# Expert weight preparation on the Pool queue: fp16 high halves loaded by casting DMAs instead of being computed from the staged fp32 copy

A Trainium2 kernel in raw Bass, reviewed for correctness before it was run.

## The reference

~~~python
import numpy as np
import jax
import jax.numpy as jnp
def _softmax(x, axis=-1):
    return jax.nn.softmax(x, axis=axis)
def _gelu(x):
    return jax.nn.gelu(x, approximate=True)
def _silu(x):
    return jax.nn.silu(x)
def _sigmoid(x):
    return jax.nn.sigmoid(x)
def _layernorm(x, axis=-1, eps=1e-05):
    m = jnp.mean(x, axis=axis, keepdims=True)
    v = jnp.var(x, axis=axis, keepdims=True)
    return (x - m) / jnp.sqrt(v + eps)
def _scatter_add(tgt, idx, src, axis=0):
    return tgt.at[idx].add(src)
def _segment_sum(src, seg, n):
    return jax.ops.segment_sum(src, seg, n)
kernel_name = 'mk_adaln_ffn_d2_seqx_r4_dd36db'
def setup_inputs(seed: int=0):
    np.random.seed(seed)
    _w = jnp.asarray
    def _rec_inputs():
        import jax
        import jax.numpy as jnp
        _rk = jax.random.key(seed)
        x = -1.528e-05 + 0.9999 * jax.random.normal(jax.random.fold_in(_rk, 1), (32, 64, 256), jnp.float32)
        _lenS = 64 - jax.random.randint(jax.random.fold_in(_rk, 7), (32,), 0, max(1, 64 // 4) + 1, jnp.int32)
        _lenS2 = 64 - jax.random.randint(jax.random.fold_in(_rk, 8), (32,), 0, max(1, 64 // 4) + 1, jnp.int32)
        cond_1024 = -0.00608245 + 1.00131 * jax.random.normal(jax.random.fold_in(_rk, 11), (32, 256), jnp.float32)
        return (x, cond_1024)
    x, cond_1024 = _rec_inputs()
    def _L0_cond_setup():
        import jax, jax.numpy as jnp
        import numpy as np
        LATENT = 256
        key = jax.random.key(seed)
        k1, k2, k3, k4 = jax.random.split(key, 4)
        B, T, D = (64, 128, LATENT)
        h_t = jax.random.normal(k1, (B, D), dtype=jnp.float32)
        z = jax.random.normal(k2, (B, T, D), dtype=jnp.float32)
        bound = 1.0 / np.sqrt(2 * D)
        W = jax.random.uniform(k3, (D, 2 * D), minval=-bound, maxval=bound, dtype=jnp.float32)
        b = jax.random.uniform(k4, (D,), minval=-bound, maxval=bound, dtype=jnp.float32)
        alpha = jnp.full((D,), 0.1, dtype=jnp.float32)
        return {'h_t': h_t, 'z': z, 'W': W, 'b': b, 'alpha': alpha}
    _L0_cond_all = _L0_cond_setup()
    _L0_cond_in = {k: v for k, v in _L0_cond_all.items() if k in ('W', 'b', 'alpha')}
    del _L0_cond_all
    def _L0_ffn_setup():
        import jax, jax.numpy as jnp
        import numpy as np
        E, K, H, F, R = (8, 2, 256, 512, 64)
        B, S = (2, 512)
        key = jax.random.key(seed)
        k0, k1, k2, k3, k4 = jax.random.split(key, 5)
        return {'hidden_states': jax.random.normal(k0, (B, S, H), dtype=jnp.float32), 'W_A': jax.random.normal(k1, (E, R, H), dtype=jnp.float32) * 0.02, 'W_B': jax.random.normal(k2, (E, F, R), dtype=jnp.float32) * 0.02, 'W_up': jax.random.normal(k3, (E, F, H), dtype=jnp.float32) * 0.02, 'W_down': jax.random.normal(k4, (E, H, F), dtype=jnp.float32) * 0.02}
    _L0_ffn_all = _L0_ffn_setup()
    _L0_ffn_in = {k: v for k, v in _L0_ffn_all.items() if k in ('W_A', 'W_B', 'W_up', 'W_down')}
    del _L0_ffn_all
    def _L1_cond_setup():
        import jax, jax.numpy as jnp
        import numpy as np
        N, T, D, H = (128, 128, 256, 256)
        key = jax.random.key(seed)
        k1, k2, k3, k4 = jax.random.split(key, 4)
        x = jax.random.normal(k1, (N, T, D), dtype=jnp.float32)
        h0 = jax.random.normal(k2, (N, H), dtype=jnp.float32)
        Wx = jax.random.normal(k3, (D, H), dtype=jnp.float32) / np.sqrt(D)
        Wh = jax.random.normal(k4, (H, H), dtype=jnp.float32) / np.sqrt(H)
        b = jnp.zeros((H,), dtype=jnp.float32)
        return {'x': x, 'h0': h0, 'Wx': Wx, 'Wh': Wh, 'b': b}
    _L1_cond_all = _L1_cond_setup()
    _L1_cond_in = {k: v for k, v in _L1_cond_all.items() if k in ('Wx', 'Wh', 'b')}
    del _L1_cond_all
    def _L1_ffn_setup():
        import jax, jax.numpy as jnp
        import numpy as np
        EMBED_DIM = 256
        HIDDEN = 4 * EMBED_DIM
        BATCH, SEQ = (4, 1024)
        EPS = 1e-05
        def _quant_weight(w):
            s = jnp.clip(jnp.mean(jnp.abs(w)), EPS, None)
            wq = jnp.clip(jnp.round(w / s), -1.0, 1.0) * s
            return w + jax.lax.stop_gradient(wq - w)
        def _quant_act(x):
            scale = 127.0 / jnp.clip(jnp.max(jnp.abs(x), axis=-1, keepdims=True), EPS, None)
            xq = jnp.clip(jnp.round(x * scale), -128.0, 127.0) / scale
            return x + jax.lax.stop_gradient(xq - x)
        def _bitlinear(x, w):
            return jnp.einsum('bsi,oi->bso', _quant_act(x), _quant_weight(w))
        key = jax.random.key(seed)
        k1, k2, k3 = jax.random.split(key, 3)
        x = jax.random.normal(k1, (BATCH, SEQ, EMBED_DIM), dtype=jnp.float32)
        w1 = jax.random.normal(k2, (HIDDEN, EMBED_DIM), dtype=jnp.float32) * (1.0 / np.sqrt(EMBED_DIM))
        w2 = jax.random.normal(k3, (EMBED_DIM, HIDDEN), dtype=jnp.float32) * (1.0 / np.sqrt(HIDDEN))
        return {'x': x, 'w1': w1, 'w2': w2}
    _L1_ffn_all = _L1_ffn_setup()
    _L1_ffn_in = {k: v for k, v in _L1_ffn_all.items() if k in ('w1', 'w2')}
    del _L1_ffn_all
    return {'x': x, 'cond_1024': cond_1024, 'L0_cond_W': _L0_cond_in['W'], 'L0_cond_b': _L0_cond_in['b'], 'L0_cond_alpha': _L0_cond_in['alpha'], 'L0_ffn_W_A': _L0_ffn_in['W_A'], 'L0_ffn_W_B': _L0_ffn_in['W_B'], 'L0_ffn_W_up': _L0_ffn_in['W_up'], 'L0_ffn_W_down': _L0_ffn_in['W_down'], 'L1_cond_Wx': _L1_cond_in['Wx'], 'L1_cond_Wh': _L1_cond_in['Wh'], 'L1_cond_b': _L1_cond_in['b'], 'L1_ffn_w1': _L1_ffn_in['w1'], 'L1_ffn_w2': _L1_ffn_in['w2']}
def reference(x, cond_1024, L0_cond_W, L0_cond_b, L0_cond_alpha, L0_ffn_W_A, L0_ffn_W_B, L0_ffn_W_up, L0_ffn_W_down, L1_cond_Wx, L1_cond_Wh, L1_cond_b, L1_ffn_w1, L1_ffn_w2):
    import jax
    import jax.numpy as jnp
    def _L0_cond_ref(h_t, z, W, b, alpha):
        import jax, jax.numpy as jnp
        import numpy as np
        LATENT = 256
        D = h_t.shape[-1]
        Wh = W[:, :D]
        Wz = W[:, D:]
        leak = 1.0 - alpha
        def step(h, z_t):
            gate = jax.nn.sigmoid(h @ Wh.T + z_t @ Wz.T + b)
            h_new = jnp.tanh(h * leak + gate * z_t)
            return (h_new, h_new)
        _, hs = jax.lax.scan(step, h_t, jnp.swapaxes(z, 0, 1))
        return jnp.swapaxes(hs, 0, 1)
    def _L0_ffn_ref(hidden_states, W_A, W_B, W_up, W_down):
        import jax, jax.numpy as jnp
        import numpy as np
        E, K, H, F, R = (8, 2, 256, 512, 64)
        B, S = (2, 512)
        orig_shape = hidden_states.shape
        x = hidden_states.reshape(-1, orig_shape[-1])
        num_experts = W_A.shape[0]
        gate_hidden = jnp.einsum('nh,erh->ner', x, W_A)
        scores = jnp.sqrt(jnp.sum(gate_hidden * gate_hidden, axis=-1))
        topk_scores, topk_idx = jax.lax.top_k(scores, K)
        topk_w = jax.nn.softmax(topk_scores, axis=-1)
        w_full = jnp.sum(jax.nn.one_hot(topk_idx, num_experts, dtype=topk_w.dtype) * topk_w[..., None], axis=1)
        g = jnp.einsum('ner,efr->nef', gate_hidden, W_B)
        up = jnp.einsum('nh,efh->nef', x, W_up)
        y = jnp.einsum('nef,ehf->neh', jax.nn.silu(g) * up, W_down)
        out = jnp.einsum('neh,ne->nh', y, w_full)
        return out.reshape(orig_shape)
    def _L1_cond_ref(x, h0, Wx, Wh, b):
        import jax, jax.numpy as jnp
        import numpy as np
        N, T, D, H = (128, 128, 256, 256)
        xW = jnp.einsum('ntd,dh->nth', x, Wx) + b
        def step(h_prev, xw_t):
            h_next = jnp.tanh(xw_t + h_prev @ Wh)
            return (h_next, h_next)
        _, hs = jax.lax.scan(step, h0, jnp.swapaxes(xW, 0, 1))
        return jnp.swapaxes(hs, 0, 1)
    def _L1_ffn_ref(x, w1, w2):
        import jax, jax.numpy as jnp
        import numpy as np
        EMBED_DIM = 256
        HIDDEN = 4 * EMBED_DIM
        BATCH, SEQ = (4, 1024)
        EPS = 1e-05
        def _quant_weight(w):
            s = jnp.clip(jnp.mean(jnp.abs(w)), EPS, None)
            wq = jnp.clip(jnp.round(w / s), -1.0, 1.0) * s
            return w + jax.lax.stop_gradient(wq - w)
        def _quant_act(x):
            scale = 127.0 / jnp.clip(jnp.max(jnp.abs(x), axis=-1, keepdims=True), EPS, None)
            xq = jnp.clip(jnp.round(x * scale), -128.0, 127.0) / scale
            return x + jax.lax.stop_gradient(xq - x)
        def _bitlinear(x, w):
            return jnp.einsum('bsi,oi->bso', _quant_act(x), _quant_weight(w))
        h = jax.nn.gelu(_bitlinear(x, w1), approximate=False)
        return _bitlinear(h, w2)
    x = x + _L0_ffn_ref(_L0_cond_ref(cond_1024, x, L0_cond_W, L0_cond_b, L0_cond_alpha), L0_ffn_W_A, L0_ffn_W_B, L0_ffn_W_up, L0_ffn_W_down)
    x = x + _L1_ffn_ref(_L1_cond_ref(x, cond_1024, L1_cond_Wx, L1_cond_Wh, L1_cond_b), L1_ffn_w1, L1_ffn_w2)
    return x
_drawn_inputs = setup_inputs
def setup_inputs(seed=0):
    import zlib
    import numpy as np
    out = dict(_drawn_inputs(seed))
    spreads = {'L0_cond_alpha': (0.10000000149011612, 0.6), 'L1_cond_b': (0.0, 2.0)}
    factors = {'cond_1024': 2.678,
     'L0_cond_W': 8.0,
     'L0_cond_b': 8.0,
     'L0_ffn_W_A': 8.0,
     'L0_ffn_W_B': 8.0,
     'L0_ffn_W_up': 8.0,
     'L0_ffn_W_down': 8.0,
     'L1_cond_Wh': 5.788}
    for name, (base, spread) in spreads.items():
        noise = np.random.default_rng([zlib.crc32(name.encode()), seed]).standard_normal(out[name].shape)
        drawn = base * np.exp(spread * noise) if base else spread * noise
        out[name] = jnp.asarray(drawn.astype(out[name].dtype))
    for name, factor in factors.items():
        out[name] = (out[name] * factor).astype(out[name].dtype)
    return out
~~~

## The kernel before

This version passed the check below.

Parts that the change does not touch are left out, as marked.

~~~python
import numpy as np
import concourse.bass as bass
from concourse import mybir
from contextlib import ExitStack
F32 = mybir.dt.float32
F16 = mybir.dt.float16
I32 = mybir.dt.int32
ALU = mybir.AluOpType
ACT = mybir.ActivationFunctionType
AXX = mybir.AxisListType.X
P = 128
BATCH, STEPS, D = 32, 64, 256
KT = D // P
E, R, F = 8, 64, 512
FT = F // P
HID = 4 * D
HT = HID // P
NTOK = BATCH * STEPS
TILES = NTOK // P
SPT = P // BATCH
STILES = 2 * NTOK // P + E - 1
BIG = 3.0e38
EPS = 1e-5
ROUND = 1536.0
def live(t, count=TILES):
    return not isinstance(t, int) or 0 <= t < count
def later(n):
    return not isinstance(n, int) or n >= 1
def adaln_ffn(nc, x_fm, x_tm, h0_fm, w0, biases, alpha, wa, wb, wup, wdn, w1c, w1, w2, out):
    hs_dram = nc.dram_tensor("hs_rows", (NTOK, 2 * D), F16, kind="Internal").ap()
    ga_dram = nc.dram_tensor("gate_rows", (NTOK * E, 2 * R), F16, kind="Internal").ap()
    y_dram = nc.dram_tensor("y_rows", (STILES * P, D), F32, kind="Internal").ap()
    ctx = ExitStack()
    with ctx:
        def sb(name, shape, dt=F32):
            return ctx.enter_context(nc.sbuf_tensor(name, shape, dt))
        def sem(name):
            return ctx.enter_context(nc.semaphore(name))
# ... lines 39 to 56 left out
        leak = sb("leak", [P, KT, BATCH])
        stage = [sb(f"stage{i}", [P, 4096]) for i in range(2)]
        rows = stage[1][:, :].rearrange("p (t d) -> p t d", t=TILES)
        wa_s = sb("wa_s", [P, 2, KT, E * R], F16)
        wb_s = sb("wb_s", [P, 2, E, F], F16)
        wup_s = sb("wup_s", [P, 2, KT, E, F], F16)
        wdn_s = sb("wdn_s", [P, 2, FT, E, D], F16)
        w1_q = sb("w1_q", [P, KT, HID], F16)
        w2_q = sb("w2_q", [P, HT, D], F16)
# ... lines 66 to 83 left out
        best = sb("best", [P, 2, TILES])
        pick = sb("pick", [P, 2, E, TILES])
        both = sb("both", [P, E, TILES], F16)
        total = sb("total", [P, E, TILES])
        cum = sb("cum", [P, E, TILES])
        count = sb("count", [P, E])
        count_i = sb("count_i", [P, E], I32)
        ntile_i = sb("ntile_i", [P, E], I32)
        ntile = sb("ntile", [P, E])
        tile_end = sb("tile_end", [P, E])
        shift = sb("shift", [P, E])
        slots = sb("slots", [P, E, TILES])
        slot = sb("slot", [P, 2, TILES])
        slot_i = sb("slot_i", [P, 2, TILES], I32)
        slot_hi_i = sb("slot_hi_i", [P, 2, TILES], I32)
        slot_lo_i = sb("slot_lo_i", [P, 2, TILES], I32)
        slot_hi = sb("slot_hi", [P, 2, TILES], F16)
        slot_lo = sb("slot_lo", [P, 2, TILES], F16)
        le = sq[:, 0:STILES * E].rearrange("p (j e) -> p j e", e=E)
        near = sb("near", [P, STILES + 3])
        word = sb("word", [P, STILES])
        word_i = sb("word_i", [P, STILES], I32)
        row_of_slot = sb("row_of_slot", [P, STILES, 2], I32)
        root = sb("root", [P, 2, TILES])
        root_q = sb("root_q", [P, 2, TILES])
        diff = sb("diff", [P, TILES])
        mixw = sb("mixw", [P, 2, TILES])
        idx = [sb(f"idx{i}", [P, 2], I32) for i in range(2)]
        xs = [sb(f"xs{i}", [P, 2 * D], F16) for i in range(2)]
        xt = [sb(f"xt{i}", [P, 2, KT, P], F16) for i in range(2)]
        gs = [sb(f"gs{i}", [P, 2 * R], F16) for i in range(2)]
        gh_s = [sb(f"gh_s{i}", [P, P], F16) for i in range(2)]
        terms = sb("terms", [P, 2, SPT, KT, BATCH, 2])
        silu, act = (terms[:, c].rearrange("p s k b a -> p (s k b a)") for c in range(2))
        free_w = wrec[:, :, :, :].rearrange("p m k d -> p (m k d)")
        act_s = free_w[:, 0:F].bitcast(F16).rearrange("p (a f) -> p a f", a=2)
        act_t = free_w[:, F:2 * F].bitcast(F16).rearrange("p (a k t) -> p a k t", a=2, k=FT)
        xa = free_w[:, 2 * F:2 * F + D]
        x1_s = free_w[:, 2 * F + D:2 * F + 2 * D].bitcast(F16).rearrange("p (a d) -> p a d", a=2)
        x1t = free_w[:, 2 * F + 2 * D:2 * F + 3 * D].bitcast(F16).rearrange("p (a k t) -> p a k t", a=2, k=KT)
        peak = sb("peak", [P, 4])
        deq1 = [sb(f"deq1{i}", [P, 1]) for i in range(2)]
        peak2 = sb("peak2", [P, 4])
        quant2 = [sb(f"quant2{i}", [P, 1]) for i in range(2)]
        deq2 = sb("deq2", [P, TILES])
        c_round = sb("c_round", [P, 1])
        c_inv127 = sb("c_inv127", [P, 1])
        n_w = 2 * F + 3 * D
        xq = free_w[:, n_w:n_w + D // 2].bitcast(F16)
        xqt = free_w[:, n_w + D // 2:n_w + D].bitcast(F16).rearrange("p (k t) -> p k t", k=KT)
        free = z[:, :, :].rearrange("p k t -> p (k t)")
        n_oh, n_at = TILES * P // 2, TILES * STILES
        oh = [free[:, c * n_oh:(c + 1) * n_oh].bitcast(F16).rearrange("p (t s) -> p t s", s=P) for c in range(2)]
        at_tile = free[:, 2 * n_oh:2 * n_oh + n_at].bitcast(F16).rearrange("p (c t j) -> p c t j", c=2, t=TILES)
        id_tile = free[:, 2 * n_oh + n_at:2 * n_oh + 2 * n_at].bitcast(F16
                       ).rearrange("p (c t j) -> p c t j", c=2, t=TILES)
        free_hi = z_hi[:, :, :].rearrange("p k t -> p (k t)").bitcast(F32)
        hid = [free_hi[:, c * HID:(c + 1) * HID] for c in range(2)]
        free_lo = z_lo[:, :, :].rearrange("p k t -> p (k t)").bitcast(F32)
        hq = free[:, 3 * n_oh + n_oh // 2:4 * n_oh].bitcast(F16)
        hqt = free[:, 2 * n_oh:2 * n_oh + n_oh // 2].bitcast(F16).rearrange("p (k t) -> p k t", k=HT)
        y_sb, ya, yb, out_sb = ([free_lo[:, (2 * b + c) * D:(2 * b + c + 1) * D] for c in range(2)]
                                for b in range(4))
        def squares_of(t):
            return silu if isinstance(t, int) and t == TILES - 1 else sq
        bank = [ctx.enter_context(nc.psum_tensor(f"bank{i}", [P, 512], F32)) for i in range(8)]
        def fm(b, n=KT):
            return bank[b][:, 0:n * P].rearrange("p (k t) -> p k t", k=n)
        def fm16(b, n):
            return bank[b][:, 0:n * P // 2].bitcast(F16).rearrange("p (k t) -> p k t", k=n)
        s_round = sem("s_round")
        s_const = sem("s_const")
        s_in = sem("s_in")
        s_bias = sem("s_bias")
        s_wrec = [sem(f"s_wrec{i}") for i in range(2)]
        s_zfirst = sem("s_zfirst")
        s_z = [sem(f"s_z{i}") for i in range(4)]
        s_rows = sem("s_rows")
        s_stage = [sem(f"s_stage{i}") for i in range(2)]
        s_restage = [sem(f"s_restage{i}") for i in range(2)]
        s_w0 = sem("s_w0")
        s_wz = sem("s_wz")
        s_pool = sem("s_pool")
        s_zs = sem("s_zs")
        s_wa = sem("s_wa")
        s_wts = sem("s_wts")
        s_prep = sem("s_prep")
        s_h0 = sem("s_h0")
        pre_ready = sem("pre_ready")
        z_ready = sem("z_ready")
        gate_ready = sem("gate_ready")
        v_ready = sem("v_ready")
        hi_ready = sem("hi_ready")
        h_ready = sem("h_ready")
        lo_ready = sem("lo_ready")
        hl_done = sem("hl_done")
        rows_t = sem("rows_t")
        rows_out = sem("rows_out")
        rows_st = [sem(f"rows_st{i}") for i in range(2)]
        gate_mm = sem("gate_mm")
        ga_hi_r = sem("ga_hi_r")
        ga_lo_r = sem("ga_lo_r")
        ga_st = [sem(f"ga_st{i}") for i in range(2)]
        sq_done = sem("sq_done")
        score_done = sem("score_done")
        s_both = sem("s_both")
        s_rank = sem("s_rank")
        s_top = sem("s_top")
        s_root = sem("s_root")
        s_diff = sem("s_diff")
        s_mix = sem("s_mix")
        s_oh = sem("s_oh")
        s_inv = sem("s_inv")
        s_at = sem("s_at")
        s_id = sem("s_id")
        s_route = sem("s_route")
        s_word = sem("s_word")
        idx_ready = sem("idx_ready")
        gathered = [sem(f"gathered{i}") for i in range(2)]
        gathered_g = [sem(f"gathered_g{i}") for i in range(2)]
        xt_mm = sem("xt_mm")
        xt_ready = sem("xt_ready")
        gh_mm = sem("gh_mm")
        gh_ready = sem("gh_ready")
        g_mm = sem("g_mm")
        u_mm = sem("u_mm")
        silu_r = sem("silu_r")
        act_r = sem("act_r")
        act_hi_r = sem("act_hi_r")
        act_lo_r = sem("act_lo_r")
        at_mm = sem("at_mm")
        at_hi_r = sem("at_hi_r")
        at_lo_r = sem("at_lo_r")
        y_mm = sem("y_mm")
        y_out = sem("y_out")
        y_st = [sem(f"y_st{i}") for i in range(2)]
        s_wsum = sem("s_wsum")
        s_thr = sem("s_thr")
        s_wmean = sem("s_wmean")
        s_wq = sem("s_wq")
        c_gath = [sem(f"c_gath{i}") for i in range(2)]
        c_xa = sem("c_xa")
        x1_ready = sem("x1_ready")
        x1_hi_r = sem("x1_hi_r")
        x1_split = sem("x1_split")
        x1t_mm = sem("x1t_mm")
        x1t_ready = sem("x1t_ready")
        pre2 = sem("pre2")
        h2_ready = sem("h2_ready")
        lo2 = sem("lo2")
        htm_mm = sem("htm_mm")
        in_peak, in_floor, in_scale = (sem(f"in_{x}") for x in ("peak", "floor", "scale"))
        hid_half, hid_peak = (sem(f"hid_{x}") for x in ("half", "peak"))
        gs_ready = sem("gs_ready")
        xq_ready = sem("xq_ready")
        xqt_mm = sem("xqt_mm")
        xqt_ready = sem("xqt_ready")
        up_mm = sem("up_mm")
        gelu_done = sem("gelu_done")
        qs_ready = sem("qs_ready")
        hq_ready = sem("hq_ready")
        hqt_mm = sem("hqt_mm")
        hqt_ready = sem("hqt_ready")
        down_mm = sem("down_mm")
        out_ready = sem("out_ready")
        out_st = [sem(f"out_st{i}") for i in range(2)]
        s_h0b = sem("s_h0b")
        waited = sem("waited")
        waited_dve = sem("waited_dve")
        block = ctx.enter_context(nc.Block())
        UPE = E * F
        staged = [[(stage[0][:, 0:KT * E * R].rearrange("p (k n) -> p k n", k=KT), wa.rearrange("(k p) n -> p k n", p=P))],
                  [(stage[1][0:R, :], wb), (stage[1][R:P, :], wb)]]
        staged += [[(stage[k][:, 0:UPE], wup[k * P:(k + 1) * P, :])] for k in range(KT)]
        staged += [[(stage[k][:, :].rearrange("p (k n) -> p k n", k=2),
                     wdn[2 * k * P:(2 * k + 2) * P, :].rearrange("(k p) n -> p k n", p=P))] for k in range(2)]
        wst = [stage[0][:, c * KT * HID:(c + 1) * KT * HID] for c in range(2)]
        wq = [w1_q[:, :, :].rearrange("p k n -> p (k n)"), w2_q[:, :, :].rearrange("p k n -> p (k n)")]
        @block.sync
        def _(sp):
            def load_z(a, b, done):
                sp.dma_start(z[:, :, a:b], x_fm[:, a:b].rearrange("(k p) t -> p k t", p=P)).then_inc(done, 16)
            load_z(0, P, s_zfirst)
            for m in (1, 0):
                sp.dma_start(wrec[:, m], w0[m].rearrange("(k p) n -> p k n", p=P)).then_inc(s_wrec[m], 16)
            sp.dma_start(h0[:, :, :], h0_fm.rearrange("(k p) b -> p k b", p=P)).then_inc(s_in, 16)
            zq = NTOK // 4
            load_z(P, zq, s_z[0])
            for n in range(2):
                for dst, src in staged[n]:
                    sp.dma_start(dst, src).then_inc(s_stage[n], 16)
            for c in range(1, 4):
                load_z(c * zq, (c + 1) * zq, s_z[c])
            sp.dma_start(wrec[:, 2:4], w1c.rearrange("m (k p) n -> p m k n", p=P)).then_inc(s_rows, 16)
            def store_rows(tile, par):
                sp.wait_ge(rows_out, tile + 1)
                sp.dma_start(hs_dram[bass.ds(tile * P, P), :], hs_out[par][:, :]).then_inc(rows_st[par], 16)
            def store_gates(tile, par):
                sp.wait_ge(ga_lo_r, 2 * tile + 2)
                sp.dma_start(ga_dram[bass.ds(tile * P * E, P * E), :].rearrange("(p e) c -> p (e c)", e=E),
                             ga_s[par][:, :, :, :].rearrange("p e a r -> p (e a r)")).then_inc(ga_st[par], 16)
            store_rows(0, 0)
            with sp.Fori(0, (TILES - 2) // 2) as i:
                store_rows(2 * i + 1, 1)
                store_gates(2 * i, 0)
                store_rows(2 * i + 2, 0)
                store_gates(2 * i + 1, 1)
            store_rows(TILES - 1, 1)
            store_gates(TILES - 2, 0)
            store_gates(TILES - 1, 1)
            def store_y(j, par):
                sp.wait_ge(y_out, j + 1)
                sp.dma_start(y_dram[bass.ds(j * P, P), :], y_sb[par][:, :]).then_inc(y_st[par], 16)
            with sp.Fori(0, STILES // 2) as i:
                store_y(2 * i, 0)
                store_y(2 * i + 1, 1)
            store_y(STILES - 1, 0)
            def store_out(tile, par):
                sp.wait_ge(out_ready, tile + 1)
                sp.dma_start(out[bass.ds(tile * P, P), :], out_sb[par][:, :]).then_inc(out_st[par], 16)
            with sp.Fori(0, TILES // 2) as i:
                store_out(2 * i, 0)
                store_out(2 * i + 1, 1)
            sp.wait_ge(out_st[0], 16 * TILES // 2)
            sp.wait_ge(out_st[1], 16 * TILES // 2)
        @block.gpsimd
        def _(pool):
            own = [0]
            def then_wait(ins):
                own[0] += 1
                ins.then_inc(s_pool, 1)
                pool.wait_ge(s_pool, own[0])
            zq = TILES // 4
            def high(hi, src):
                return pool.tensor_scalar(hi, src, 1.0, 0.0, ALU.mult, ALU.add)
            def load_staged(n):
                for dst, src in staged[n]:
                    pool.dma_start(dst, src).then_inc(s_restage[n % 2], 16)
            def split_z(tile):
                cols = slice(tile * P, (tile + 1) * P)
                then_wait(high(z_hi[:, :, cols], z[:, :, cols]))
                pool.tensor_tensor(z_lo[:, :, cols], z[:, :, cols], z_hi[:, :, cols], ALU.subtract).then_inc(s_zs, 1)
            pool.memset(ident[:, :], 0.0).then_inc(s_pool, 1)
            pool.memset(before[:, :], 1.0).then_inc(s_pool, 1)
            pool.memset(ones[:, :], 1.0)
            own[0] = 2
            pool.wait_ge(s_pool, 2)
            pool.affine_select(out=ident[:, :], in_=ident[:, :], compare_op=ALU.not_equal, fill=1.0,
                               base=0, pattern=[[-1, P]], channel_multiplier=1)
            pool.affine_select(out=before[:, :], in_=before[:, :], compare_op=ALU.is_ge, fill=0.0,
                               base=-1, pattern=[[1, P]], channel_multiplier=-1).then_inc(s_const, 1)
            for tile in range(2):
                pool.wait_ge((s_zfirst, s_z[0])[tile], 16)
                split_z(tile)
            def split(hi, lo, src):
                then_wait(high(hi, src))
                return pool.tensor_tensor(lo, src, hi, ALU.subtract)
            pool.wait_ge(s_stage[0], 16)
            then_wait(split(wa_s[:, 0], wa_s[:, 1], stage[0][:, 0:KT * E * R].rearrange("p (k n) -> p k n", k=KT)))
            pool.sem_inc(s_wa, 1)
            load_staged(2)
            for tile in range(2, TILES):
                if tile % zq == 0:
                    pool.wait_ge(s_z[tile // zq], 16)
                split_z(tile)
            pool.wait_ge(s_stage[1], 32)
            then_wait(split(wb_s[:, 0], wb_s[:, 1], stage[1][:, :].rearrange("p (e f) -> p e f", e=E)))
            load_staged(3)
            for k in range(KT):
                pool.wait_ge(s_restage[k], 16)
                src = stage[k][:, 0:UPE].rearrange("p (e f) -> p e f", e=E)
                then_wait(split(wup_s[:, 0, k], wup_s[:, 1, k], src))
                load_staged(4 + k)
            for k in range(2):
                pool.wait_ge(s_restage[k], 32)
                src = stage[k][:, :].rearrange("p (k e f) -> p k e f", k=2, e=E)
                for t in range(2):
                    then_wait(split(wdn_s[:, 0, 2 * k + t], wdn_s[:, 1, 2 * k + t], src[:, t]))
            pool.sem_inc(s_wts, 1)
            pool.dma_start(stage[0][:, 0:KT * HID].rearrange("p (k n) -> p k n", k=KT),
                           w1.rearrange("(k p) n -> p k n", p=P)).then_inc(s_restage[0], 16)
            pool.dma_start(stage[0][:, KT * HID:2 * KT * HID].rearrange("p (k n) -> p k n", k=HT),
                           w2.rearrange("(k p) n -> p k n", p=P)).then_inc(s_restage[0], 16)
            pool.dma_start(rows, x_tm.rearrange("(t p) d -> p t d", p=P)).then_inc(s_restage[1], 16)
            pool.iota(iota_slot[:, :], pattern=[[1, P]], base=0, channel_multiplier=0,
                      allow_small_or_imprecise_dtypes=True)
            pool.iota(iota_tile[:, :], pattern=[[1, STILES]], base=0, channel_multiplier=0,
                      allow_small_or_imprecise_dtypes=True)
            pool.iota(iota_tile_e[:, :, :], pattern=[[1, STILES], [0, E]], base=0, channel_multiplier=0,
                      allow_small_or_imprecise_dtypes=True)
            pool.iota(token_id[:, :], pattern=[[P, TILES]], base=0, channel_multiplier=1,
                      allow_small_or_imprecise_dtypes=True)
            pool.iota(rev_e[:, :, :], pattern=[[-1, E], [0, TILES]], base=E, channel_multiplier=0,
                      allow_small_or_imprecise_dtypes=True)
            pool.memset(onesf[:, :], 1.0).then_inc(s_const, 1)
            pool.wait_ge(s_rows, 16)
            for m in (2, 3):
                then_wait(split(wrec_hi[:, m], wrec_lo[:, m], wrec[:, m]))
            for c in range(2):
                pool.wait_ge(s_at, c + 1)
                pool.tensor_tensor(id_tile[:, c], at_tile[:, c],
                                   token_id[:, :].unsqueeze(2).broadcast_to([P, TILES, STILES]), ALU.mult
                                   ).then_inc(s_id, 1)
            pool.wait_ge(s_route, 1)
            pool.wait_ge(rows_st[0], 16 * TILES // 2)
            pool.wait_ge(rows_st[1], 16 * TILES // 2)
            pool.wait_ge(ga_st[0], 16 * TILES // 2)
            pool.wait_ge(ga_st[1], 16 * TILES // 2)
            def gather_h(j, par):
                if live(j - 2, STILES):
                    pool.wait_ge(xt_mm, j - 1)
                    pool.wait_ge(gh_mm, j - 1)
                pool.tensor_copy(idx[par][:, 0:2], row_of_slot[:, bass.ds(j, 1), :].rearrange("p a c -> p (a c)")
                                 ).then_inc(idx_ready, 1)
                pool.wait_ge(idx_ready, j + 1)
                pool.sem_inc(waited, 1)
                pool.indirect_dma_start(out=xs[par][:, :], out_offset=None, in_=hs_dram,
                                        in_offset=bass.IndirectOffsetOnAxis(ap=idx[par][:, 0:1], axis=0)
                                        ).then_inc(gathered[par], 16)
                pool.indirect_dma_start(out=gs[par][:, :], out_offset=None, in_=ga_dram,
                                        in_offset=bass.IndirectOffsetOnAxis(ap=idx[par][:, 1:2], axis=0)
                                        ).then_inc(gathered_g[par], 16)
            gather_h(0, 0)
            gather_h(1, 1)
            with pool.Fori(1, STILES // 2) as i:
                gather_h(2 * i, 0)
                gather_h(2 * i + 1, 1)
            gather_h(STILES - 1, 0)
            pool.wait_ge(y_st[0], 16 * ((STILES + 1) // 2))
            pool.wait_ge(y_st[1], 16 * (STILES // 2))
            def gather_y(t, par):
                if live(t - 2):
                    pool.wait_ge(x1_ready, t - 1)
                pool.tensor_copy(idx[par][:, 0:2], slot_i[:, :, bass.ds(t, 1)].rearrange("p c a -> p (c a)")
                                 ).then_inc(idx_ready, 1)
                pool.wait_ge(idx_ready, t + STILES + 1)
                pool.sem_inc(waited, 1)
                for c, dst in enumerate((ya[par], yb[par])):
                    pool.indirect_dma_start(out=dst[:, :], out_offset=None, in_=y_dram,
                                            in_offset=bass.IndirectOffsetOnAxis(ap=idx[par][:, c:c + 1], axis=0)
                                            ).then_inc(c_gath[par], 16)
            def split_x1(t):
                pool.wait_ge(x1_hi_r, t + 1)
                pool.sem_inc(waited, 1)
                row = rows[:, bass.ds(t, 1), :].rearrange("p a d -> p (a d)")
                pool.tensor_tensor(x1_s[:, 1, :], row, x1_s[:, 0, :], ALU.subtract).then_inc(x1_split, 1)
            def quantise_hidden(t, par):
                pool.wait_ge(qs_ready, t + 1)
                if live(t - 1):
                    pool.wait_ge(hqt_mm, t)
                pool.sem_inc(waited, 1)
                pool.tensor_scalar(hq[:, :], hid[par][:, :], quant2[par][:, :], ROUND, ALU.mult, ALU.add
                                   ).then_inc(hq_ready, 1)
            def tanh_tile(k, par):
                if live(k - 3):
                    quantise_hidden(k - 3, 1 - par)
                if live(k + 2):
                    split_x1(k + 2)
                if live(k + 4):
                    gather_y(k + 4, par)
            gather_y(0, 0)
            gather_y(1, 1)
            gather_y(2, 0)
# ... lines 447 to 625 left out
        def _(pe):
# ... lines 627 to 636 left out
            def recur(par, s, m, lo_sem, n):
# ... lines 638 to 648 left out
                for ft in range(KT):
                    fcols = slice(ft * P, (ft + 1) * P)
                    for kt in range(KT):
                        ins = mm(fm(par)[:, ft, cols], wrec_hi[:, m, kt, fcols], h_lo[pp][:, kt, pcols],
                                 start=False, stop=True, skip_group_check=True)
                return ins
            def z_project(t, par, ft):
                tc = bass.ds(t * P, P)
# ... lines 657 to 666 left out
            def gates_of(t, par, first, end):
# ... lines 668 to 672 left out
                for n, (kt, a, b) in list(enumerate(todo))[first:end]:
                    h = (h_hi, h_lo)[a][par]
                    ins = mm(o, h[:, kt, :], wa_s[:, b, kt, :], start=n == 0, stop=n == 5)
                if end == 6:
                    ins.then_inc(gate_mm, 1)
# ... lines 678 to 724 left out
            def experts():
                packed = pe.snap(word_reg, min_val=0, max_val=E ** 4 - 1)
                found = {}
                def expert(c):
                    if c not in found:
                        found[c] = pe.snap((packed >> 3 * (c + 1)) & (E - 1), min_val=0, max_val=E - 1)
                    return found[c]
                return expert
            parts = ((0, 0), (0, 1), (1, 0))
            def w_slice(w, part, kt, e):
                return w[:, part, kt, bass.ds(e, 1), :].rearrange("p a n -> p (a n)")
            def transposed_h(j, par):
                pe.wait_ge(gathered[par], 8 * (j - par) + 16)
# ... lines 738 to 747 left out
            def gate_product(j, par, e):
# ... lines 749 to 751 left out
                for part in range(2):
                    ins = mm(bank[2][:, :], gh_s[par][:, :],
                             wb_s[:, part, bass.ds(e, 1), :].rearrange("p a n -> p (a n)"), start=part == 0, stop=part == 1)
                ins.then_inc(g_mm, 1)
            def up(j, par, kt, e):
# ... lines 757 to 760 left out
                for n, (a, b) in enumerate(parts):
                    ins = mm(bank[4 + par][:, :], xt[par][:, b, kt, :], w_slice(wup_s, a, kt, e),
                             start=kt == 0 and n == 0, stop=kt == KT - 1 and n == 2)
                if kt == KT - 1:
# ... lines 765 to 776 left out
            def down(j, e):
# ... lines 778 to 783 left out
                for n, (ft, a, b) in enumerate(todo):
                    if n == 2 * FT:
                        pe.wait_ge(at_lo_r, j + 1)
                    ins = mm(bank[6][:, 0:D], act_t[:, a, ft, :], w_slice(wdn_s, b, ft, e),
                             start=n == 0, stop=n == len(todo) - 1)
                ins.then_inc(y_mm, 1)
# ... lines 790 to 930 left out
        def _(dve):
# ... lines 932 to 937 left out
            def by_token(x):
                return x.rearrange("p e t -> p t e")
            ve.memset(c_round[:, :], ROUND).then_inc(s_round, 1)
            ve.memset(c_inv127[:, :], 1.0 / 127.0)
# ... lines 942 to 945 left out
            link(ve.tensor_copy(wrec_hi[:, 1], wrec[:, 1]))
            ve.tensor_tensor(wrec_lo[:, 1], wrec[:, 1], wrec_hi[:, 1], ALU.subtract)
            dve.wait_ge(s_bias, 32)
            ve.tensor_copy(bias_s[0:1, :, :], bias_f[0:1, :, :])
            link(ve.tensor_copy(bias_s[32:33, :, :], bias_f[32:33, :, :]))
            link(ve.tensor_tensor(bias_s[32:33, :, :], bias_f[32:33, :, :], bias_s[32:33, :, :], ALU.subtract))
            dve.sem_inc(s_wz, 1)
            dve.wait_ge(s_w0, 1)
            ve.tensor_tensor(wrec_lo[:, 0], wrec[:, 0], wrec_hi[:, 0], ALU.subtract)
            dve.wait_ge(s_in, 32)
            last = slice(P - BATCH, P)
            link(ve.tensor_copy(h_hi[1][:, :, last], h0[:, :, :]))
            link(ve.tensor_tensor(h_lo[1][:, :, last], h0[:, :, :], h_hi[1][:, :, last], ALU.subtract))
            dve.sem_inc(s_h0, 1)
            link(ve.tensor_scalar(leak_in[:, :], leak_in[:, :], -1.0, 1.0, ALU.mult, ALU.add))
# ... lines 961 to 966 left out
            def flat(x):
                return x.rearrange("p k b a -> p (k b a)")
            def gate_tile(k, par):
                for s in range(SPT):
# ... lines 971 to 982 left out
                    ve.tensor_tensor(h_lo[par][:, :, cols], h32[:, :, :], h_hi[par][:, :, cols],
                                     ALU.subtract).then_inc(lo_ready, 1)
                    nxt = terms[:, par, s + 1] if s + 1 < SPT else terms[:, 1 - par, 0]
                    ve.tensor_tensor(nxt[:, :, :, 1], h32[:, :, :], leak[:, :, :], ALU.mult).then_inc(hl_done, 1)
# ... lines 987 to 999 left out
            def gates_low(t, par, half):
                dve.wait_ge(ga_hi_r, t + 1)
                es = slice(half * E // 2, (half + 1) * E // 2)
                ve.tensor_tensor(ga_s[par][:, es, 1, :], bank[4 + par][:, :].rearrange("p (e r) -> p e r", e=E)[:, es, :],
                                 ga_s[par][:, es, 0, :], ALU.subtract).then_inc(ga_lo_r, 1)
            def sum_squares(t, half):
                dve.wait_ge(sq_done, 2 * t + half + 1)
# ... lines 1007 to 1024 left out
            dve.wait_ge(s_const, 2)
            src = score
            for c in range(2):
                link(ve.tensor_reduce(top[:, c, :], by_token(src[:, :, :]), AXX, ALU.max))
                link(ve.tensor_tensor(rt_a[:, :, :], src[:, :, :],
                                      top[:, c:c + 1, :].broadcast_to([P, E, TILES]), ALU.is_equal))
                link(ve.tensor_tensor(rt_b[:, :, :], rt_a[:, :, :], rev_e[:, :, :], ALU.mult))
# ... lines 1032 to 1034 left out
                if c == 0:
                    link(ve.scalar_tensor_tensor(score2[:, :, :], pick[:, 0], -BIG, score[:, :, :],
                                                 ALU.mult, ALU.add))
                    src = score2
            dve.sem_inc(s_top, 1)
            ve.tensor_tensor(both[:, :, :], pick[:, 0], pick[:, 1], ALU.add).then_inc(s_both, 1)
# ... lines 1041 to 1047 left out
            link(ve.tensor_tensor_scan(flat(cum[:, :, :]), onesf[:, :], flat(total[:, :, :]), 0.0, ALU.mult, ALU.add))
            link(ve.tensor_tensor(cum[:, :, :], cum[:, :, :], total[:, :, :], ALU.subtract))
            link(ve.tensor_reduce(count[:, :], total[:, :, :], AXX, ALU.add))
            link(ve.tensor_scalar(count_i[:, :], count[:, :], float(P - 1), None, ALU.add))
            link(ve.tensor_scalar(ntile_i[:, :], count_i[:, :], 7, None, ALU.arith_shift_right))
            link(ve.tensor_copy(ntile[:, :], ntile_i[:, :]))
            link(ve.tensor_tensor_scan(tile_end[:, :], onesf[:, 0:E], ntile[:, :], 0.0, ALU.mult, ALU.add))
            link(ve.tensor_tensor(shift[:, :], tile_end[:, :], ntile[:, :], ALU.subtract))
            link(ve.scalar_tensor_tensor(shift[:, :], shift[:, :], float(P), cum[:, :, 0], ALU.mult, ALU.subtract))
            link(ve.tensor_tensor(slots[:, :, :], cum[:, :, :],
                                  shift[:, :].unsqueeze(2).broadcast_to([P, E, TILES]), ALU.add))
# ... lines 1059 to 1093 left out
            link(ve.tensor_scalar(root[:, :, :], root[:, :, :], 0.5, None, ALU.mult))
            link(ve.tensor_tensor(diff[:, :], root[:, 0, :], root[:, 1, :], ALU.subtract))
            dve.sem_inc(s_diff, 1)
            def copy_xt(j, par):
# ... lines 1098 to 1107 left out
            def expert_tile(j, par):
# ... lines 1109 to 1117 left out
                if live(j, STILES):
                    dve.wait_ge(act_hi_r, j + 1)
                    ve.tensor_tensor(act_s[:, 1, :], act[:, :], act_s[:, 0, :], ALU.subtract).then_inc(act_lo_r, 1)
                if live(j + 2, STILES):
                    copy_xt(j + 2, par)
            link(ve.tensor_copy(h_hi[1][:, :, last], h0[:, :, :]))
            link(ve.tensor_tensor(h_lo[1][:, :, last], h0[:, :, :], h_hi[1][:, :, last], ALU.subtract))
            dve.sem_inc(s_h0b, 1)
            copy_xt(0, 0)
# ... lines 1127 to 1136 left out
            dve.sem_inc(s_thr, 1)
            low = free[:, 0:KT * HID]
            for c in range(2):
                expert_tile(3 + 2 * c, 1)
                link(ve.tensor_scalar(low, wst[c], wthr[:, 1, c:c + 1], None, ALU.is_lt))
                expert_tile(4 + 2 * c, 0)
                link(ve.scalar_tensor_tensor(wq[c], wst[c], wthr[:, 0, c:c + 1], low, ALU.is_gt, ALU.subtract))
            dve.sem_inc(s_wq, 1)
            with dve.Fori(2, (STILES - 5) // 2) as i:
# ... lines 1146 to 1149 left out
            def row_of(t):
                return rows[:, bass.ds(t, 1), :].rearrange("p a d -> p (a d)")
            def combine_first(t, par):
                dve.wait_ge(c_gath[par], 16 * (t - par) + 32)
# ... lines 1154 to 1169 left out
            for t in range(2):
# ... lines 1171 to 1173 left out
                if t == 0:
                    dve.wait_ge(x1_hi_r, 1)
                    ve.tensor_tensor(x1_s[:, 1, :], row_of(0), x1_s[:, 0, :], ALU.subtract).then_inc(x1_split, 1)
            def peak_input(t):
                dve.wait_ge(htm_mm, t + 1)
# ... lines 1179 to 1208 left out
            def tanh_tile(k, par):
                early = isinstance(k, int) and k < 2
                for s in range(SPT):
                    if live(k):
# ... lines 1213 to 1215 left out
                        ve.tensor_tensor(h_lo[par][:, :, cols], h32[:, :, :], h_hi[par][:, :, cols],
                                         ALU.subtract).then_inc(lo2, 1)
                    if s == 0:
                        if live(k - 3):
# ... lines 1220 to 1255 left out
def kernel(x, cond_1024, L0_cond_W, L0_cond_b, L0_cond_alpha, L0_ffn_W_A, L0_ffn_W_B, L0_ffn_W_up,
# ... lines 1257 to 1261 left out
    arrays = {
# ... lines 1263 to 1267 left out
        "alpha": np.asarray(L0_cond_alpha),
        "wa": np.asarray(L0_ffn_W_A).transpose(2, 0, 1).reshape(D, E * R),
        "wb": np.asarray(L0_ffn_W_B).transpose(2, 0, 1).reshape(R, E * F),
        "wup": np.asarray(L0_ffn_W_up).transpose(2, 0, 1).reshape(D, E * F),
        "wdn": np.asarray(L0_ffn_W_down).transpose(2, 0, 1).reshape(F, E * D),
        "w1c": np.stack([np.asarray(L1_cond_Wh), np.asarray(L1_cond_Wx)]),
        "w1": np.asarray(L1_ffn_w1).T,
# ... lines 1275 to 1278 left out
    args = [nc.dram_tensor(k, a.shape, F32, kind="ExternalInput").ap() for k, a in arrays.items()]
    out = nc.dram_tensor("out", (NTOK, D), F32, kind="ExternalOutput").ap()
    adaln_ffn(nc, *args, out)
    got = run_bass_kernel_spmd(nc, [arrays], core_ids=[0]).results[0]["out"]
    return got.reshape(STEPS, BATCH, D).transpose(1, 0, 2)
~~~

## The change

Each expert weight is kept as an fp16 high half plus an fp16 remainder. Until now the Pool engine produced both halves from an fp32 copy staged in SBUF. This version lets Pool-issued DMAs cast the fp32 weights straight from DRAM into the high halves of `wa_s`, `wb_s`, `wup_s` and `wdn_s`. Pool then runs only the subtraction for the low half, which removes one pass per weight, and some of the casts overlap with the `split_z` work.

~~~diff
--- before.py
+++ after.py
@@ -165,8 +165,9 @@
         s_wz = sem("s_wz")
         s_pool = sem("s_pool")
         s_zs = sem("s_zs")
         s_wa = sem("s_wa")
+        s_cast = [sem(f"s_cast{i}") for i in range(4)]
         s_wts = sem("s_wts")
         s_prep = sem("s_prep")
         s_h0 = sem("s_h0")
         pre_ready = sem("pre_ready")
@@ -337,29 +338,46 @@
                 split_z(tile)
             def split(hi, lo, src):
                 then_wait(high(hi, src))
                 return pool.tensor_tensor(lo, src, hi, ALU.subtract)
+            def low(lo, hi, src):
+                return pool.tensor_tensor(lo, src, hi, ALU.subtract)
+            def cast_up(k):
+                pool.dma_start(wup_s[:, 0, k].rearrange("p e f -> p (e f)"), wup[k * P:(k + 1) * P, :]
+                               ).then_inc(s_cast[2], 16)
+            pool.dma_start(wa_s[:, 0], wa.rearrange("(k p) n -> p k n", p=P)).then_inc(s_cast[0], 16)
             pool.wait_ge(s_stage[0], 16)
-            then_wait(split(wa_s[:, 0], wa_s[:, 1], stage[0][:, 0:KT * E * R].rearrange("p (k n) -> p k n", k=KT)))
+            pool.wait_ge(s_cast[0], 16)
+            then_wait(low(wa_s[:, 1], wa_s[:, 0], stage[0][:, 0:KT * E * R].rearrange("p (k n) -> p k n", k=KT)))
             pool.sem_inc(s_wa, 1)
+            for r in range(2):
+                pool.dma_start(wb_s[r * R:(r + 1) * R, 0].rearrange("p e f -> p (e f)"), wb).then_inc(s_cast[1], 16)
             load_staged(2)
+            cast_up(0)
             for tile in range(2, TILES):
                 if tile % zq == 0:
                     pool.wait_ge(s_z[tile // zq], 16)
                 split_z(tile)
             pool.wait_ge(s_stage[1], 32)
-            then_wait(split(wb_s[:, 0], wb_s[:, 1], stage[1][:, :].rearrange("p (e f) -> p e f", e=E)))
+            pool.wait_ge(s_cast[1], 32)
+            then_wait(low(wb_s[:, 1], wb_s[:, 0], stage[1][:, :].rearrange("p (e f) -> p e f", e=E)))
             load_staged(3)
+            cast_up(1)
             for k in range(KT):
                 pool.wait_ge(s_restage[k], 16)
+                pool.wait_ge(s_cast[2], 16 * k + 16)
                 src = stage[k][:, 0:UPE].rearrange("p (e f) -> p e f", e=E)
-                then_wait(split(wup_s[:, 0, k], wup_s[:, 1, k], src))
+                then_wait(low(wup_s[:, 1, k], wup_s[:, 0, k], src))
                 load_staged(4 + k)
+                pool.dma_start(wdn_s[:, 0, 2 * k:2 * k + 2].rearrange("p k e d -> p k (e d)"),
+                               wdn[2 * k * P:(2 * k + 2) * P, :].rearrange("(k p) n -> p k n", p=P)
+                               ).then_inc(s_cast[3], 16)
             for k in range(2):
                 pool.wait_ge(s_restage[k], 32)
+                pool.wait_ge(s_cast[3], 16 * k + 16)
                 src = stage[k][:, :].rearrange("p (k e f) -> p k e f", k=2, e=E)
                 for t in range(2):
-                    then_wait(split(wdn_s[:, 0, 2 * k + t], wdn_s[:, 1, 2 * k + t], src[:, t]))
+                    then_wait(low(wdn_s[:, 1, 2 * k + t], wdn_s[:, 0, 2 * k + t], src[:, t]))
             pool.sem_inc(s_wts, 1)
             pool.dma_start(stage[0][:, 0:KT * HID].rearrange("p (k n) -> p k n", k=KT),
                            w1.rearrange("(k p) n -> p k n", p=P)).then_inc(s_restage[0], 16)
             pool.dma_start(stage[0][:, KT * HID:2 * KT * HID].rearrange("p (k n) -> p k n", k=HT),
~~~

## The check

The check is the build for the chip, then a run in the instruction-level simulator with its race detector on. The run must end, and the outputs must be finite and agree with the reference within bounds. The ways it can end:

A. it passes
B. a data race: two accesses to the same memory (SBUF, PSUM or DRAM) that nothing orders, a PSUM bank conflict among them
C. a semaphore race: a wait that different increments can meet, or an increment or clear that is not ordered with a wait and can change what the wait sees
D. deadlock or hang: instructions wait on each other for ever, whether the build finds the cycle, the simulator stops, or the run times out
E. NaN or inf turns up in an output or on the way
F. wrong values: finite, but they differ from the reference by more than the check allows
G. a read of memory that was never written or still holds another tile's data, or an access out of bounds
H. the build refuses the kernel: no space, an operand or instruction that the hardware rules do not allow, or a check of the builder such as low-precision accumulation
I. the chip stops the program with an error

## The review, before the run

**Semaphore counts, by slot of `s_cast`**

- `s_cast[0]` has one DMA (`wa`, +16) and one wait for 16. Only one increment can meet it, so it is safe.
- `s_cast[1]` has two DMAs (`wb` into partitions 0–63 and 64–127) and one wait for 32. The wait needs the full sum, so completion order does not matter. Safe.
- `s_cast[2]` has two DMAs, `cast_up(0)` and `cast_up(1)`, each +16. The waits are `pool.wait_ge(s_cast[2], 16 * k + 16)`, so 16 and then 32.
  - `cast_up(0)` is issued before the `split_z` loop and `cast_up(1)` after `load_staged(3)`. Both come before the first wait.
  - No wait on `s_cast[2]` lies between the two issues. At the wait for 16, both DMAs may be in flight on one semaphore.
  - Sixteen can be reached by `cast_up(1)` alone, or on the chip by a mixture of engine completions from both. It does not establish that `wup_s[:, 0, 0]` has landed, yet `low(wup_s[:, 1, 0], wup_s[:, 0, 0], src)` reads it next.
- `s_cast[3]` repeats the pattern. Both `wdn` casts are issued in the `for k in range(KT)` loop. The next loop then waits for 16 and reads `wdn_s[:, 0, 0]` and `wdn_s[:, 0, 1]`.

The Trainium skill's "DMA: Bandwidth & Descriptors" says two DMAs through the same engine or queue are not ordered in completion. It also says each in-flight slot needs its own semaphore. Sharing the Pool queue therefore does not rescue these waits.

The time spent on fourteen `split_z` tiles makes early completion of `cast_up(0)` likely, but that is timing and not an ordering. `wdn` has even less slack.

The older code avoids this shape. `s_z` has one semaphore per quarter, and `gathered` and `c_gath` are split by parity. `s_restage[k]` is waited to 16 before `load_staged(4 + k)` raises it again. Nowhere in the visible code does a partial count get awaited with a second DMA outstanding.

**Buffers**

- `stage[0]` and `stage[1]`: each `low` is wrapped in `then_wait`, so the fp32 read finishes before `load_staged` overwrites the stage. Safe.
- High halves towards TensorE: `s_wa` and `s_wts` are raised only after Pool has waited on the casts. That chain is sound.
- Low halves: each is still written by Pool and followed by `then_wait`. `own` counts one step per subtraction, and the removed high pass drops both its increment and its wait. Safe.
- The four weight tensors are separate allocations and no visible view aliases them, so issuing the casts earlier overwrites nothing that can be seen here.

**Shapes and dtypes**

- `wa`: [128, 2, 512] on both sides.
- `wb`: [64, 4096] on both sides, twice.
- `wup`: [128, 4096] on both sides.
- `wdn`: [128, 2, 2048] on both sides.
- All are fp32 to fp16 and issued from Pool, the queue the same skill page requires for a cast. Partitions come from the leading dimension. Safe.

**Numerics**

The low half is computed from the high half actually stored, so a different cast rounding is absorbed in the remainder. No range risk appears at these weight scales.

**Deadlock and resources**

Every new wait has enough increments issued before it on the same in-order queue, and no DMA waits on later Pool work. Four extra semaphores bring the visible total to about 120, below the 256 on the core, of which some are reserved.

**Least trusted place**

The wait for 16 on `s_cast[2]`, with the same fault on `s_cast[3]`. A detector that treats DMA completions as independent must report that different increments can meet it. If it treats the Pool queue as first-in, first-out, the kernel passes. Two semaphores per weight, or a wait before the second issue, would close it.

Chances: A 0.25, B 0.05, C 0.61, D 0.01, E 0.01, F 0.02, G 0.01, H 0.03, I 0.01.

Forecast: C.

## The result

The version failed with a semaphore race.

~~~text
SemaphoreRace: Pool (I-272) waits for semaphore $123 s_cast2 >= 16, which can be met by Pool (I-218) (incremented it to 16) and also by Pool (I-269) (incremented it to 32): on hardware the wait may pass after either.
~~~

## The repair

A later version passed the same check. Against the failing version:

~~~diff
--- before.py
+++ after.py
@@ -160,19 +160,19 @@
         s_z = [sem(f"s_z{i}") for i in range(4)]
         s_rows = sem("s_rows")
         s_stage = [sem(f"s_stage{i}") for i in range(2)]
         s_restage = [sem(f"s_restage{i}") for i in range(2)]
         s_w0 = sem("s_w0")
         s_wz = sem("s_wz")
         s_pool = sem("s_pool")
         s_zs = sem("s_zs")
         s_wa = sem("s_wa")
-        s_cast = [sem(f"s_cast{i}") for i in range(4)]
+        s_cast = [sem(f"s_cast{i}") for i in range(6)]
         s_wts = sem("s_wts")
         s_prep = sem("s_prep")
         s_h0 = sem("s_h0")
         pre_ready = sem("pre_ready")
         z_ready = sem("z_ready")
         gate_ready = sem("gate_ready")
         v_ready = sem("v_ready")
         hi_ready = sem("hi_ready")
         h_ready = sem("h_ready")
@@ -337,19 +337,19 @@
                 pool.wait_ge((s_zfirst, s_z[0])[tile], 16)
                 split_z(tile)
             def split(hi, lo, src):
                 then_wait(high(hi, src))
                 return pool.tensor_tensor(lo, src, hi, ALU.subtract)
             def low(lo, hi, src):
                 return pool.tensor_tensor(lo, src, hi, ALU.subtract)
             def cast_up(k):
                 pool.dma_start(wup_s[:, 0, k].rearrange("p e f -> p (e f)"), wup[k * P:(k + 1) * P, :]
-                               ).then_inc(s_cast[2], 16)
+                               ).then_inc(s_cast[2 + k], 16)
             pool.dma_start(wa_s[:, 0], wa.rearrange("(k p) n -> p k n", p=P)).then_inc(s_cast[0], 16)
             pool.wait_ge(s_stage[0], 16)
             pool.wait_ge(s_cast[0], 16)
             then_wait(low(wa_s[:, 1], wa_s[:, 0], stage[0][:, 0:KT * E * R].rearrange("p (k n) -> p k n", k=KT)))
             pool.sem_inc(s_wa, 1)
             for r in range(2):
                 pool.dma_start(wb_s[r * R:(r + 1) * R, 0].rearrange("p e f -> p (e f)"), wb).then_inc(s_cast[1], 16)
             load_staged(2)
             cast_up(0)
@@ -358,28 +358,28 @@
                     pool.wait_ge(s_z[tile // zq], 16)
                 split_z(tile)
             pool.wait_ge(s_stage[1], 32)
             pool.wait_ge(s_cast[1], 32)
             then_wait(low(wb_s[:, 1], wb_s[:, 0], stage[1][:, :].rearrange("p (e f) -> p e f", e=E)))
             load_staged(3)
             cast_up(1)
             for k in range(KT):
                 pool.wait_ge(s_restage[k], 16)
-                pool.wait_ge(s_cast[2], 16 * k + 16)
+                pool.wait_ge(s_cast[2 + k], 16)
                 src = stage[k][:, 0:UPE].rearrange("p (e f) -> p e f", e=E)
                 then_wait(low(wup_s[:, 1, k], wup_s[:, 0, k], src))
                 load_staged(4 + k)
                 pool.dma_start(wdn_s[:, 0, 2 * k:2 * k + 2].rearrange("p k e d -> p k (e d)"),
                                wdn[2 * k * P:(2 * k + 2) * P, :].rearrange("(k p) n -> p k n", p=P)
-                               ).then_inc(s_cast[3], 16)
+                               ).then_inc(s_cast[4 + k], 16)
             for k in range(2):
                 pool.wait_ge(s_restage[k], 32)
-                pool.wait_ge(s_cast[3], 16 * k + 16)
+                pool.wait_ge(s_cast[4 + k], 16)
                 src = stage[k][:, :].rearrange("p (k e f) -> p k e f", k=2, e=E)
                 for t in range(2):
                     then_wait(low(wdn_s[:, 1, 2 * k + t], wdn_s[:, 0, 2 * k + t], src[:, t]))
             pool.sem_inc(s_wts, 1)
             pool.dma_start(stage[0][:, 0:KT * HID].rearrange("p (k n) -> p k n", k=KT),
                            w1.rearrange("(k p) n -> p k n", p=P)).then_inc(s_restage[0], 16)
             pool.dma_start(stage[0][:, KT * HID:2 * KT * HID].rearrange("p (k n) -> p k n", k=HT),
                            w2.rearrange("(k p) n -> p k n", p=P)).then_inc(s_restage[0], 16)
             pool.dma_start(rows, x_tm.rearrange("(t p) d -> p t d", p=P)).then_inc(s_restage[1], 16)
~~~

## Which parts matter

Each of these was run through the same check:

- only the part of the repair at lines 346 to 346 (from `).then_inc(s_cast[2], 16)`) of the failing version: deadlocked ("DeadlockException: Deadlock detected! / simulate(): machine quiescent with 30 timeline(s) still parked — deadlock: /   core 0 I-124: parked on SemWait { wait: SyncWait { sync_type: semaphore, id: 137, ant_name: Some("rows_out"), wait_mode: sem_ge_imm, wait_value: Some(16), wait_reg: None }, receive_overhead_ns: 0 }")
- only the part of the repair at lines 373 to 376 (from `).then_inc(s_cast[3], 16)`) of the failing version: was refused by the build ("IndexError: list index out of range /   line 1299, in kernel: adaln_ffn(nc, *args, out) /   line 310, in adaln_ffn: @block.gpsimd")
- the repair without its part at lines 169 to 169 (from `s_cast = [sem(f"s_cast{i}") for i in range(4)]`) of the failing version: was refused by the build ("IndexError: list index out of range /   line 1299, in kernel: adaln_ffn(nc, *args, out) /   line 310, in adaln_ffn: @block.gpsimd")
- the repair without its part at lines 367 to 367 (from `pool.wait_ge(s_cast[2], 16 * k + 16)`) of the failing version: deadlocked ("DeadlockException: Deadlock detected! / simulate(): machine quiescent with 30 timeline(s) still parked — deadlock: /   core 0 I-124: parked on SemWait { wait: SyncWait { sync_type: semaphore, id: 139, ant_name: Some("rows_out"), wait_mode: sem_ge_imm, wait_value: Some(16), wait_reg: None }, receive_overhead_ns: 0 }")
- only the part of the repair at lines 169 to 169 (from `s_cast = [sem(f"s_cast{i}") for i in range(4)]`) of the failing version: failed with a semaphore race, as before
- only the part of the repair at lines 367 to 367 (from `pool.wait_ge(s_cast[2], 16 * k + 16)`) of the failing version: failed with a semaphore race, as before

## Why

**The fault.** `cast_up(k)` raises `s_cast[2]` by 16 on each call, and it is called twice. The wait in the `wup` loop is `pool.wait_ge(s_cast[2], 16 * k + 16)`, so 16 for k = 0 and 32 for k = 1.

Pool's code order is:

1. `load_staged(2)`, then `cast_up(0)`;
2. the `split_z` loop;
3. the waits on `s_stage[1]` and `s_cast[1]`, then the `wb` subtraction;
4. `load_staged(3)`, then `cast_up(1)`;
5. at k = 0, `pool.wait_ge(s_restage[k], 16)` and then the wait for 16 on `s_cast[2]`.

Nothing between the two casts waits on `s_cast[2]`. The other waits do not help: the DMAs behind `s_z`, `s_stage[1]`, `s_cast[1]` and `s_restage[0]` up to 16 do not include `cast_up(0)`. So at step 5 both casts can be outstanding, and the wait asks for half of their joint total.

The message fits this count. `s_cast2` has exactly two increments, so I-218 is `cast_up(0)` and I-269 is `cast_up(1)`. I-272 is the k = 0 wait, the only one for 16. In the simulated run the increments came in the expected order, to 16 and then to 32. The checker objects because nothing forces that order. If the wait passes early, `low(wup_s[:, 1, k], wup_s[:, 0, k], src)` can read a high half that has not landed.

**The repair.** `cast_up(k)` now raises `s_cast[2 + k]`, and the wait becomes `pool.wait_ge(s_cast[2 + k], 16)`. Each of these semaphores has one DMA and one wait for its full count, and the `wdn` casts get `s_cast[4 + k]` in the same way. This is a cure, because the wait now establishes that this particular DMA has landed.

**What the runs decide.**

- The wait alone (line 367) fails with the same race. Both casts still raise `s_cast[2]`.
- The increment alone (line 346) deadlocks. `cast_up(1)` moves to `s_cast[3]`, `s_cast[2]` stops at 16, and the k = 1 wait asks for 32.
- The full repair without line 367 deadlocks by the same count. The increment and its wait must change together.
- Line 169 alone leaves the race. Leaving it out gives an `IndexError`, because the list has no element 4. It only supplies the names.
- Lines 373 to 376 alone also give an `IndexError`, so that run says nothing about the race.

The deadlock messages name a timeline parked on `rows_out` >= 16. The only visible wait of that form is SP's `store_rows`. The code that raises `rows_out` is left out, so the chain from Pool's stuck wait to that one cannot be followed here.

**What is not settled.** `s_cast[3]` has the same shape. Both `wdn` casts are issued in the `for k in range(KT)` loop, and the next loop waits for 16 while both may be in flight. The checker stopped at `s_cast2` and never named it. A version with only the `wup` half repaired, on semaphores of its own, was not run; by the same argument it should fail on `s_cast[3]`.

`s_cast[1]` also has two DMAs, but its only wait asks for 32, the full sum. The repair leaves it alone and passes.

## On a chip

It could do harm on a chip: the "DMA: Bandwidth & Descriptors" page of the Trainium skill reports that when two in-flight DMAs share a semaphore, early engine completions of the second can fill the count of the first, and stale data was read that way on trn2. Here the low half of `wup` would be computed against a high half that had partly not arrived, giving wrong weights with no error. No chip run of this kernel is shown, and the work between the two casts should make the early pass unlikely but does not exclude it.

## The review in hindsight

The review chose C and named the wait that the checker reported. The deciding step was "No wait on `s_cast[2]` lies between the two issues", set beside the wait for 16 when the total is 32. It also separated this from `s_cast[1]`, whose wait needs the full sum, and the repair bears that out by leaving `s_cast[1]` as it was.

One step is loose. "Sixteen can be reached by `cast_up(1)` alone" is close to the checker's wording, but on a chip the mixture, which the review also names, is the stronger case. The skill page says an engine's semaphore write lands after every earlier write from that engine. Both casts span 128 partitions, so both should use all 16 engines.

The review did not work out that the waits on `s_stage[1]`, `s_cast[1]` and `s_restage[0]` leave `cast_up(0)` uncovered. That would have closed one way out. The 0.25 on a pass rested on the checker treating the Pool queue as first-in, first-out; the result shows that it does not.

## What to carry to other kernels

When a change replaces an engine instruction by a DMA, list for every wait all the increments of its semaphore that may already have been issued when the wait is reached. If they add up to more than the awaited value, and no wait before the later issue makes it follow the counted transfer, the wait by itself does not prove that any one transfer has landed, even when all come from one queue. Then check that the wait asks for the full sum, or that each in-flight transfer has its own semaphore, waited to its full count. Change increment and wait together: moving only the increments here left a wait for 32 on a semaphore that stops at 16.
